# A change to a kernel

A Trainium2 kernel in raw Bass. Each change is traced through the code before it is run; then its result is given, and at the end why.

## The inputs

From the reference program:

~~~python
kernel_name = 'mk_prb_d1_jaxref_r8_d39e0a'
_drawn_inputs = setup_inputs
def setup_inputs(seed: int=0):
    np.random.seed(seed)
    _w = jnp.asarray
    def _L0_attn_setup():
        import jax, jax.numpy as jnp
        import numpy as np
        NUM_BUCKETS = 63
        def _rp_bucket(N):
            rel = jnp.arange(N)[None, :] - jnp.arange(N)[:, None]
            half = NUM_BUCKETS // 2
            return (jnp.clip(rel, -half, half) + half).astype(jnp.int32)
        key = jax.random.key(seed)
        ks = jax.random.split(key, 7)
        B, N, C, H = (4, 128, 128, 16)
        hd = C // H
        g = lambda k, shp, sc: jax.random.normal(k, shp, jnp.float32) * sc
        return {'x': g(ks[0], (B, N, C), 1.0), 'w_qkv': g(ks[1], (3 * C, C), C ** (-0.5)), 'w_proj': g(ks[2], (C, C), C ** (-0.5)), 'b_proj': jnp.zeros((C,), jnp.float32), 'rpe_q_table': g(ks[3], (H, hd, NUM_BUCKETS), 0.02), 'rpe_k_table': g(ks[4], (H, hd, NUM_BUCKETS), 0.02), 'rpe_v_table': g(ks[5], (H, NUM_BUCKETS, hd), 0.02)}
    _L0_attn_in = _L0_attn_setup()
    def _L0_ffn_setup():
        import jax, jax.numpy as jnp
        import numpy as np
        E = 64
        K = 6
        CAP = 64
        ROUTE_SCALE = 1.0
        key = jax.random.key(seed)
        ks = jax.random.split(key, 9)
        B, S, D, I = (2, 128, 128, 88)
        SI = 2 * I
        s = 0.02
        return {'x': jax.random.normal(ks[0], (B, S, D), jnp.float32), 'gate_w': jax.random.normal(ks[1], (E, D), jnp.float32) * s, 'gate_b': jnp.zeros((E,), jnp.float32), 'w1': jax.random.normal(ks[2], (E, I, D), jnp.float32) * s, 'w2': jax.random.normal(ks[3], (E, D, I), jnp.float32) * s, 'w3': jax.random.normal(ks[4], (E, I, D), jnp.float32) * s, 'ws1': jax.random.normal(ks[5], (SI, D), jnp.float32) * s, 'ws2': jax.random.normal(ks[6], (D, SI), jnp.float32) * s, 'ws3': jax.random.normal(ks[7], (SI, D), jnp.float32) * s}
    _L0_ffn_in = _L0_ffn_setup()
    _d = {'L0_attn_x': _L0_attn_in['x'], 'L0_attn_w_qkv': _L0_attn_in['w_qkv'], 'L0_attn_w_proj': _L0_attn_in['w_proj'], 'L0_attn_b_proj': _L0_attn_in['b_proj'], 'L0_attn_rpe_q_table': _L0_attn_in['rpe_q_table'], 'L0_attn_rpe_k_table': _L0_attn_in['rpe_k_table'], 'L0_attn_rpe_v_table': _L0_attn_in['rpe_v_table'], 'L0_ffn_gate_w': _L0_ffn_in['gate_w'], 'L0_ffn_gate_b': _L0_ffn_in['gate_b'], 'L0_ffn_w1': _L0_ffn_in['w1'], 'L0_ffn_w2': _L0_ffn_in['w2'], 'L0_ffn_w3': _L0_ffn_in['w3'], 'L0_ffn_ws1': _L0_ffn_in['ws1'], 'L0_ffn_ws2': _L0_ffn_in['ws2'], 'L0_ffn_ws3': _L0_ffn_in['ws3']}
    _x0 = _d['L0_attn_x']
    _d['L0_attn_x'] = jax.random.normal(jax.random.fold_in(jax.random.key(seed), 1), (4, 1024, 128), dtype=_x0.dtype)
    del _x0
    return _d
def setup_inputs(seed=0):
    import zlib
    import numpy as np
    out = dict(_drawn_inputs(seed))
    spreads = {'L0_attn_b_proj': (0.0, 0.367), 'L0_ffn_gate_b': (0.0, 0.8)}
    factors = {'L0_attn_rpe_q_table': 39.96,
     'L0_attn_rpe_k_table': 64.0,
     'L0_attn_rpe_v_table': 16.493,
     'L0_ffn_gate_w': 8.0,
     'L0_ffn_w1': 8.0,
     'L0_ffn_w2': 8.0,
     'L0_ffn_w3': 8.0,
     'L0_ffn_ws1': 8.0,
     'L0_ffn_ws2': 8.0,
     'L0_ffn_ws3': 8.0}
    for name, (base, spread) in spreads.items():
        noise = np.random.default_rng([zlib.crc32(name.encode()), seed]).standard_normal(out[name].shape)
        drawn = base * np.exp(spread * noise) if base else spread * noise
        out[name] = jnp.asarray(drawn.astype(out[name].dtype))
    for name, factor in factors.items():
        out[name] = (out[name] * factor).astype(out[name].dtype)
    return out
~~~

## The kernel

This version passes the check below. Parts that the changes do not touch are left out, as marked.

~~~python
from contextlib import ExitStack
import concourse.bass as bass
from concourse import mybir
F32 = mybir.dt.float32
BF16 = mybir.dt.bfloat16
I32 = mybir.dt.int32
ALU = mybir.AluOpType
ACT = mybir.ActivationFunctionType
AX = mybir.AxisListType
P = 128
COMBOS = 6
K_PART = [0, 0, 1, 1, 0, 2]
Q_PART = [0, 1, 0, 1, 2, 0]
TILE = 32
WIN = 3 * TILE
DIST = 4 * TILE - 1
ROW_M = 64
ROW_C = 67
ROW_K = 73
ROWS = 76
DROW = 1024 + 128
# ... lines 22 to 24 left out
def wait(eng, sem, value):
    if not isinstance(value, int) or value > 0:
        eng.wait_ge(sem, value)
# ... lines 28 to 33 left out
def value_kind(variant, s):
    if variant == 0:
        return 0
    if variant == 1:
# ... lines 38 to 45 stand in the diff
    G = T // 512
    H = 16
    HD = C // H
    HEADS = B * H
    NJ = N // P
    E = gate_b.shape[1]
    I = w1.shape[2]
    SC = float(HD) ** -0.5
    TOPK, CAP = 6, 64
# ... lines 55 to 57 left out
    with ctx:
        def sb(name, shape, dt=F32):
            return ctx.enter_context(nc.sbuf_tensor(name, shape, dt))
        def sem(name):
            return ctx.enter_context(nc.semaphore(name))
        def dram(name, shape, dt=F32):
            return nc.dram_tensor(name, shape, dt, kind="Internal").ap()
        q_stack = dram("q_stack", [H * HD, COMBOS, T], BF16)
# ... lines 66 to 72 stand in the diff
        dp_d = dram("dp_d", [DIST, DROW])
        xb_d = dram("xb_d", [E * CAP, C])
        yb_d = dram("yb_d", [E * CAP, C])
# ... lines 76 to 82 stand in the diff
        Qs = sb("Qs", [ROWS, 4, N], BF16)
        Ks = sb("Ks", [ROWS, 4, 2, N], BF16)
        Ksf = Ks[:, :, :, :].rearrange("p a b c -> p (a b c)")
        Qsf = Qs[:, :, :].rearrange("p a b -> p (a b)")
        tab = sb("tab", [ROWS, 4, 2, P], BF16)
        WT = sb("WT", [P, 4, NJ, WIN])
        Vst = sb("Vst", [P, 2, NJ, 8, 9])
        dq_e = sb("dq_e", [P, N])
        dq_s = sb("dq_s", [P, N])
        aj_e = sb("aj_e", [P, NJ, P])
        pa_s = sb("pa_s", [P, NJ, P])
        dp_e = sb("dp_e", [P, N])
        dp_s = sb("dp_s", [P, N])
# ... lines 96 to 99 left out
        ident = sb("ident", [P, P])
        zcol = sb("zcol", [P, 1])
# ... lines 102 to 104 left out
        yg = sb("yg", [P, TOPK, C])
# ... lines 106 to 108 left out
        ew2 = sb("ew2", [P, 2, 2 * C])
        exb = sb("exb", [P, 2, C])
        def cut(t, at, shape, dt=F32):
            n = 1
            for s in shape[1:]:
                n *= s
            w = n if dt == F32 else n // 2
            a = t[:, at:at + w]
            if dt != F32:
                a = a.bitcast(dt)
            names = " ".join("abcd"[:len(shape) - 1])
            kw = {"abcd"[k]: shape[k + 1] for k in range(len(shape) - 1)}
            return (a.rearrange(f"p ({names}) -> p {names}", **kw) if len(shape) > 2 else a), at + w
        at = 0
        LG, at = cut(PT, at, [P, NB, E])
        RB, at = cut(PT, at, [P, NB, E])
        RC, at = cut(PT, at, [P, NB, E])
        RD, at = cut(PT, at, [P, NB, E])
        ONf = ON[:, :, :].rearrange("p a b -> p (a b)")
        at = 0
        RV66, at = cut(ONf, at, [P, NB, E + 2])
        maskb, at = cut(ONf, at, [P, NB, E], BF16)
# ... lines 131 to 153 stand in the diff
        at = 0
        HG, at = cut(WTf, at, [P, 2, 512])
        wq_s, at = cut(WTf, at, [P, 3 * C + E])
        ws1_s, at = cut(WTf, at, [P, 2 * I])
        ws3_s, at = cut(WTf, at, [P, 2 * I])
        ws2_s, at = cut(WTf, at, [P, 2, C])
        bp_s, at = cut(WTf, at, [P, C])
        cqk, at = cut(WTf, at, [P, 2, 2 * H])
        st6, at = cut(WTf, at, [P, NB, 6])
        mean, at = cut(WTf, at, [P, NB])
# ... lines 164 to 189 stand in the diff
        xt_psum, xt_ready, qk_psum, qf_ready, kf_ready = (
            sem("xt_psum"), sem("xt_ready"), sem("qk_psum"), sem("qf_ready"), sem("kf_ready"))
        vg_psum, vg_copied = sem("vg_psum"), sem("vg_copied")
# ... lines 193 to 199 stand in the diff
            sem("route_max"), sem("route_exp"), sem("mask_ready"), sem("pos_psum"), sem("pos_read"),
            sem("idx_ready"), sem("wts_ready"))
        stack_in = [sem(f"stack_in{r}") for r in range(4)]
        wt_in = [sem(f"wt_in{r}") for r in range(4)]
# ... lines 204 to 207 left out
        dq_psum, dq_copied, dq_out, dq_in = sem("dq_psum"), sem("dq_copied"), sem("dq_out"), sem("dq_in")
        aj_psum, aj_copied, aj_out = sem("aj_psum"), sem("aj_copied"), sem("aj_out")
# ... lines 210 to 223 left out
        def iterations(eng, body):
# ... lines 225 to 230 left out
            with eng.Fori(HALF_LOOPS, LOOPS) as i:
                for r in range(4):
# ... lines 233 to 250 stand in the diff
            sp.dma_start(bp_s, b_proj.partition_broadcast(P)).then_inc(w_in, 16)
            sp.dma_start(gb_s, gate_b.partition_broadcast(P)).then_inc(w_in, 16)
# ... lines 253 to 264 stand in the diff
            sp.dma_start(dp_d[:, N:DROW], Z[0:DIST, 0:P]).then_inc(zeros_out, 16)
            sp.dma_start(pa_d.rearrange("(a p) n -> p a n", p=P), Z[:, :].rearrange("p (a n) -> p a n", n=P)).then_inc(zeros_out, 16)
            for n in range(E * CAP // 1024):
                sp.dma_start(xb_d[n * 1024:(n + 1) * 1024, :].rearrange("(p a) n -> p (a n)", p=P),
                             Z[:, :]).then_inc(zeros_out, 16)
            Zb = Z[0:H, :].bitcast(BF16)
# ... lines 271 to 298 stand in the diff
            def load_stacks(i, c):
                h, r = (4 * i + c) % HEADS, c % 4
                b, hh = batch_of(h), h % H
                tok = bass.ds(b * N, N)
                qs = q_stack.rearrange("(h d) n t -> h (d n) t", h=H)[bass.ds(hh, 1), :, tok].rearrange("a n t -> (a n) t")
                sp.dma_start(Qs[0:48, r, :], qs).then_inc(stack_in[r], 16)
                sp.dma_start(Qs[ROW_M:ROW_M + 9, r, :], q_far[bass.ds(hh, 1), :, tok].rearrange("a n t -> (a n) t")
                             ).then_inc(stack_in[r], 16)
                ks = k_stack.rearrange("(h d) n t -> h (d n) t", h=H)[bass.ds(hh, 1), :, tok].rearrange("a n t -> (a n) t")
                kf = k_far[bass.ds(hh, 1), :, tok].rearrange("a (v n) t -> n (a v) t", v=2)
                for v in range(2):
# ... lines 310 to 316 stand in the diff
            def window_out(c, i, part):
                h = 4 * i + c
                sp.wait_ge(s2_read, SLOTS * h + 8 * part + 8)
                wait(sp, pa_in, 16 * h)
                for s in range(4):
                    src = rows(PT[:, :], 0, PT[TILE * s:TILE * s + TILE, 0:1].ap)
                    base = PT[TILE * s:TILE * s + TILE, TILE * s + 4 * part * (N + P):TILE * s + 4 * part * (N + P) + WIN]
                    src = rows(base, base.offset, [list(base.ap[0]), [N + P, 4], [1, WIN]])
                    sp.dma_start(shear(s, 4 * part, 4 * part + 4, pa_d), src).then_inc(pa_out[part], 16)
# ... lines 326 to 333 stand in the diff
                if on(-1):
                    sp.wait_ge(pa_out[0], 64 * h)
                    sp.wait_ge(pa_out[1], 64 * h)
# ... lines 337 to 348 stand in the diff
                    sp.dma_start(aj_d.rearrange("(a p) n -> p a n", p=P), aj_e[:, :, :]).then_inc(aj_out, 16)
                    sp.wait_ge(aj_out, 16 * (h + 3))
                    wait(sp, s2_ready, SLOTS * (h - 1))
# ... lines 352 to 390 left out
            with sp.Fori(0, G) as g:
                sp.wait_ge(pj_add, g + 1)
                sp.dma_start(ov[:, bass.ds(g * 4, 4), :], X[:, bass.ds(g * 4, 4), :]).then_inc(stored, 16)
# ... lines 394 to 461 stand in the diff
                for k in range(TOPK):
# ... lines 463 to 485 left out
        @block.tensor
# ... lines 487 to 529 stand in the diff
                mm(PS[:, m, :], trib, maskb[:, 8 * m:8 * m + 8, :].rearrange("p a e -> p (a e)"), stop=False)
# ... lines 531 to 700 left out
        @block.scalar
# ... lines 702 to 725 stand in the diff
            act.wait_ge(wts_ready, 1)
            act.wait_ge(pads_set, 1)
# ... lines 728 to 775 left out
        def _(dve):
            n = [0]
            def step(ins):
# ... lines 779 to 785 stand in the diff
            for a in range(2):
                ins = dve.tensor_copy(TV[:, :, 4 * a:4 * a + 4, :].rearrange("p h v d -> p v h d"),
# ... lines 788 to 797 stand in the diff
            step(dve.tensor_tensor(tmpn[:, 1, :], tmpn[:, 0, :], tmpn[:, 0, :], ALU.mult))
# ... lines 799 to 803 left out
            dve.sem_inc(stats_ready, 1)
# ... lines 805 to 834 stand in the diff
                    src = PS[:, 3 + a, 0:384].rearrange("p (q n) -> p q n", q=2)
                    for q in range(2):
                        dve.tensor_copy(
                            VRf[:, bass.ds(g // 2, 1), bass.ds((g % 2) * 4 + 2 * a + q, 1), :, :].rearrange("p b j h d -> p (b j h) d"),
# ... lines 839 to 857 stand in the diff
            dve.wait_ge(vg_copied, G)
# ... lines 859 to 907 left out
            def iteration(i, c, peeled):
                h = 4 * i + c
                on = lambda m: (not peeled) or 0 <= c + m < HEADS
                for s in range(SLOTS):
# ... lines 912 to 933 left out
                    if s == 4 and on(0):
# ... lines 935 to 937 left out
                        dve.tensor_tensor(Vst[:, c % 2, :, :, 0:HD], v.unsqueeze(2).broadcast_to([P, NJ, 8, HD]),
                                          t.unsqueeze(1).broadcast_to([P, NJ, 8, HD]), ALU.add).then_inc(v_ready, 1)
                    if s == 6 and on(-2):
                        hh = h - 2
                        dve.wait_ge(fin_psum, h - 1)
# ... lines 943 to 949 stand in the diff
                    if s == 9 and on(2):
                        dve.wait_ge(aj_psum, h + 3)
                        wait(dve, aj_out, 16 * (h + 2))
# ... lines 953 to 988 left out
def kernel(**inputs):
# ... lines 990 to 993 left out
    H, HD, NBK = a["attn_rpe_q_table"].shape
    C = H * HD
    E, D = a["ffn_gate_w"].shape
    I = a["ffn_w1"].shape[1]
# ... lines 998 to 1006 stand in the diff
            t[h, :, 0, h] = table[h, :, lower]
# ... lines 1008 to 1017 stand in the diff
            k = value_kind(v, s)
# ... lines 1019 to 1025 left out
    arrays = {
        "x": a["attn_x"],
        "wqkvg": np.concatenate([wqkv.T, a["ffn_gate_w"].T], axis=1),
        "w_proj": a["attn_w_proj"].T,
# ... lines 1030 to 1037 stand in the diff
        "w1": a["ffn_w1"].transpose(2, 0, 1),
        "w3": a["ffn_w3"].transpose(2, 0, 1),
        "w2": a["ffn_w2"].transpose(2, 0, 1),
        "ws1": a["ffn_ws1"].T,
        "ws3": a["ffn_ws3"].T,
# ... lines 1043 to 1049 stand in the diff
    }
    nc = bacc.Bacc("TRN2", target_bir_lowering=False, num_devices=1)
    args, feed = [], {}
    for name, v in arrays.items():
        v = np.ascontiguousarray(v)
        feed[f"in_{name}"] = v
        args.append(nc.dram_tensor(f"in_{name}", v.shape, mybir.dt.from_np(v.dtype), kind="ExternalInput").ap())
# ... lines 1057 to 1060 left out
~~~

## The check

Each version is built for the chip and then run in the instruction-level simulator with its race detector on. The run must end, and the outputs must be finite and agree with the reference within bounds. A version can fail by a data race, a semaphore race, a deadlock, NaN or inf, wrong values, a read of memory that it has not written, or a refusal by the build. The simulator fills memory that was never written with NaN and refuses most reads of bytes that still belong to an earlier tile.

## Change 1, to the kernel above

~~~diff
--- before.py
+++ after.py
@@ -38,8 +38,8 @@
         return 1
     r = {2: -1, 3: 4}.get(variant, variant - 4)
     return None if abs(s - r) <= 1 else (0 if s < r else 1)
-def program(nc, x, wqkvg, w_proj, b_proj, rk_far, rq_far, rk_rows, rq_rows, rv_rows, rv_far,
-            gate_b, w1, w3, w2, ws1, ws3, ws2, ident_c, tri_c, part_c, kconst_c, vmask_c, slot_c, out):
+def program(nc, x, wqkvg, w_proj, b_proj, rk_far, rq_far, rk_dist, rq_dist, rv_rows, rv_far,
+            gate_b, w1, w3, w2, ws1, ws3, ws2, ident_c, tri_c, kconst_c, vmask_c, slot_c, out):
     B, N, C = x.shape
     T = B * N
     NB = T // P
@@ -66,7 +66,7 @@
         k_stack = dram("k_stack", [H * HD, COMBOS, T], BF16)
         q_far = dram("q_far", [H, 9, T], BF16)
         k_far = dram("k_far", [H, 6, T], BF16)
-        tab_stack = dram("tab_stack", [48, H, 2, P], BF16)
+        tab_stack = dram("tab_stack", [H * HD, COMBOS, 2, P], BF16)
         dq_d = dram("dq_d", [DIST, DROW])
         aj_d = dram("aj_d", [N, P])
         pa_d = dram("pa_d", [N, P])
@@ -76,7 +76,7 @@
         X = sb("X", [P, NB, C])
         XNA = sb("XNA", [P, NB, C])
         VR = sb("VR", [P, B, H, NJ, HD])
-        ON = sb("ON", [P, NB, C])
+        ON = sb("ON", [P, max(NB, 32), C])
         TV = sb("TV", [P, H, 8, HD])
         PT = sb("PT", [P, TILE + NJ * N + TILE])
         accm = sb("accm", [P, 2, N])
@@ -131,23 +131,24 @@
         assert at <= NB * C
         accf = accm[:, :, :].rearrange("p a b -> p (a b)")
         prevb, at = cut(accf, 0, [P, NB, E], BF16)
-        at = 0
-        XN, at = cut(accf, at, [P, 4, C])
-        XT, at = cut(accf, at, [P, 512])
+        pas = pa_s[:, :, :].rearrange("p a b -> p (a b)")
+        XN, at = cut(accf, 0, [P, 4, C])
+        XT, at = cut(accf, at, [P, 2, 512])
         QF, at = cut(accf, at, [P, 512])
-        KF, at = cut(accf, at, [P, 512])
-        at = 0
-        CF, at = cut(dq_e, at, [P, 512])
-        QR, at = cut(dq_e, at, [P, 512])
-        at = 0
-        KR, at = cut(dp_e, at, [P, 512])
-        CR, at = cut(dp_e, at, [P, 512])
-        at = 0
-        QP, at = cut(dq_s, at, [P, 3, 512], BF16)
-        at = 0
-        KP, at = cut(dp_s, at, [P, 3, 512], BF16)
-        pas = pa_s[:, :, :].rearrange("p a b -> p (a b)")
-        CP, at = cut(pas, 0, [P, 3, 512], BF16)
+        CF, QR = dq_e[:, 0:512], dq_e[:, 512:N]
+        KR, CR = dp_e[:, 0:512], dp_e[:, 512:N]
+        QP = [cut(dq_s, 0, [P, 3, 512], BF16)[0]]
+        KP = [cut(dp_s, 0, [P, 3, 512], BF16)[0]]
+        CP = [cut(pas, 0, [P, 3, 512], BF16)[0]]
+        fz = 0
+        QP1, fz = cut(ONf, fz, [P, 3, 512], BF16)
+        KP1, fz = cut(ONf, fz, [P, 3, 512], BF16)
+        CP1, fz = cut(ONf, fz, [P, 3, 512], BF16)
+        QP.append(QP1)
+        KP.append(KP1)
+        CP.append(CP1)
+        KF, fz = cut(ONf, fz, [P, 512])
+        Z, fz = cut(ONf, fz, [P, 1024])
         aje = aj_e[:, :, :].rearrange("p a b -> p (a b)")
         EX, at = cut(aje, 0, [P, 2, 512])
         WTf = WT[:, :, :, :].rearrange("p a b c -> p (a b c)")
@@ -164,26 +165,28 @@
         rstd, at = cut(WTf, at, [P, NB])
         tmpn, at = cut(WTf, at, [P, 2, NB])
         assert at <= 3072
-        Vf = Vst[:, :, :, :, :].rearrange("p a b c d -> p (a b c d)")
+        ygf = yg[:, :, :].rearrange("p a b -> p (a b)")
         at = 0
-        gb_s, at = cut(Vf, at, [P, E])
-        slot_s, at = cut(Vf, at, [P, E])
-        trib, at = cut(Vf, at, [P, P], BF16)
-        oneb, at = cut(Vf, at, [P, P], BF16)
-        rmax, at = cut(Vf, at, [P, NB])
-        rsum, at = cut(Vf, at, [P, NB])
-        top8, at = cut(Vf, at, [P, NB, 8])
-        assert at <= 1152
+        gb_s, at = cut(ygf, at, [P, E])
+        slot_s, at = cut(ygf, at, [P, E])
+        trib, at = cut(ygf, at, [P, P], BF16)
+        oneb, at = cut(ygf, at, [P, P], BF16)
+        rmax, at = cut(ygf, at, [P, NB])
+        rsum, at = cut(ygf, at, [P, NB])
+        top8, at = cut(ygf, at, [P, NB, 8])
+        assert at <= TOPK * C
         vm_s = dp_s[0:2, 0:8 * P]
         ewf = ew[:, :, :].rearrange("p a b -> p (a b)")
         rvf_s = ewf[0:2, 0:C]
-        part_s = sb("part_s", [48, 2, 3])
+        tres = exb
+        tprt, _ = cut(ew2[:, :, :].rearrange("p a b -> p (a b)"), 0, [P, 3, 2, P], BF16)
         PS = ctx.enter_context(nc.psum_tensor("PS", [P, 8, 512], F32))
         MISC = PS[:, 6:8, :].rearrange("p a b -> p (a b)")
         w_in, x_in, c_in, tabs_in = sem("w_in"), sem("x_in"), sem("c_in"), sem("tabs_in")
-        zero_set, one_set, zeros_out = sem("zero_set"), sem("one_set"), sem("zeros_out")
+        zero_set, one_set, zeros_out, zcol_set, k_zeroed = (
+            sem("zero_set"), sem("one_set"), sem("zeros_out"), sem("zcol_set"), sem("k_zeroed"))
         psum_zeroed, pads_set, kconst_in = sem("psum_zeroed"), sem("pads_set"), sem("kconst_in")
-        dve_step, pool_step, cut_step = sem("dve_step"), sem("pool_step"), sem("cut_step")
+        dve_step, cut_step, tab_step = sem("dve_step"), sem("cut_step"), sem("tab_step")
         bn_done, max_step, rden_ready = sem("bn_done"), sem("max_step"), sem("rden_ready")
         stats_ready, rstd_ready = sem("stats_ready"), sem("rstd_ready")
         xn_ready, xna_copied = sem("xn_ready"), sem("xna_copied")
@@ -193,7 +196,7 @@
         sh_psum, sh_exp, sh_ready, z_psum, z_added = (
             sem("sh_psum"), sem("sh_exp"), sem("sh_ready"), sem("z_psum"), sem("z_added"))
         c_psum, cf_ready, cqk_scaled = sem("c_psum"), sem("cf_ready"), sem("cqk_scaled")
-        q_cut, k_cut, c_cut, stacks_out = sem("q_cut"), sem("k_cut"), sem("c_cut"), sem("stacks_out")
+        q_cut, k_cut, c_cut, stacks_out = sem("q_cut"), sem("k_cut"), sem("c_cut"), [sem("stacks_out0"), sem("stacks_out1")]
         tv_psum, tv_ready, tabs_cut, tabs_out = (
             sem("tv_psum"), sem("tv_ready"), sem("tabs_cut"), sem("tabs_out"))
         route_max, route_exp, mask_ready, pos_psum, pos_read, idx_ready, wts_ready = (
@@ -233,18 +236,42 @@
                     body(i, 2 + r, False)
             for h in range(HEADS - 2, HEADS + 2):
                 body(0, h, True)
+        def groups(eng, body):
+            for g in range(2):
+                body(g, g % 2, 0)
+            with eng.Fori(1, max(1, G // 2 - 1)) as k:
+                for p in range(2):
+                    body(2 * k + p, p, k)
+            for g in range(max(2, G - 2), G):
+                body(g, g % 2, g // 2)
+        def after(g, n=1):
+            return not isinstance(g, int) or g + n < G
         def batch_of(h):
             b = h // H
             return b if isinstance(h, int) else nc.s_assert_within(
                 b, 0, B - 1, skip_runtime_bounds_check_because="the loops' heads are below HEADS")
         def rows(t, offset, pattern):
             return bass.AP(t.tensor, offset, pattern)
+        STORES = 16 * (3 + 3 + 4)
         ZEROS = 16 * (5 + E * CAP // 1024 + 3 * (T // 1024))
         block = ctx.enter_context(nc.Block())
         @block.sync
         def _(sp):
+            def parts_out(dst, src, part, sem_):
+                for n in range(0, COMBOS, 2):
+                    a, b = part[n], part[n + 1]
+                    s = src[:, a:a + 1, :].ap
+                    view = bass.AP(src.tensor, src[:, a:a + 1, :].offset,
+                                   [list(s[0]), [(b - a) * src.ap[1][0], 2], list(s[-1])])
+                    sp.dma_start(dst[:, n:n + 2, :], view).then_inc(sem_, 16)
+            xv = x.rearrange("b (j p) c -> p (b j) c", p=P)
+            for g in range(4):
+                n = NB // 4
+                sp.dma_start(X[:, n * g:n * g + n, :], xv[:, n * g:n * g + n, :]).then_inc(x_in, 16)
+            for dst, src in ((tres[:, 0, :], rk_dist), (tres[:, 1, :], rq_dist), (ident[:, :], ident_c)):
+                sp.dma_start(dst, src).then_inc(tabs_in, 16)
             for dst, src in ((wq_s, wqkvg), (ws1_s, ws1), (ws3_s, ws3), (wp[:, :], w_proj),
-                             (ident[:, :], ident_c), (cqk[:, 0, :], rk_far), (cqk[:, 1, :], rq_far)):
+                             (cqk[:, 0, :], rk_far), (cqk[:, 1, :], rq_far)):
                 sp.dma_start(dst, src).then_inc(w_in, 16)
             sp.dma_start(ws2_s[0:I], ws2.rearrange("c i d -> i c d")).then_inc(w_in, 16)
             sp.dma_start(RV[0:DIST, :, :], rv_rows).then_inc(w_in, 16)
@@ -253,12 +280,10 @@
             sp.dma_start(slot_s, slot_c.partition_broadcast(P)).then_inc(w_in, 16)
             sp.dma_start(vm_s, vmask_c).then_inc(w_in, 16)
             sp.dma_start(rvf_s, rv_far).then_inc(w_in, 16)
-            xv = x.rearrange("b (j p) c -> p (b j) c", p=P)
-            for g in range(4):
-                n = NB // 4
-                sp.dma_start(X[:, n * g:n * g + n, :], xv[:, n * g:n * g + n, :]).then_inc(x_in, 16)
+            sp.wait_ge(tabs_cut, 1)
+            parts_out(tab_stack[:, :, 0, :], tprt[:, :, 0, :], K_PART, tabs_out)
+            parts_out(tab_stack[:, :, 1, :], tprt[:, :, 1, :], Q_PART, tabs_out)
             sp.wait_ge(zero_set, 1)
-            Z = dp_e
             sp.dma_start(dq_d[:, 0:N], Z[0:DIST, :]).then_inc(zeros_out, 16)
             sp.dma_start(dq_d[:, N:DROW], Z[0:DIST, 0:P]).then_inc(zeros_out, 16)
             sp.dma_start(dp_d[:, 0:N], Z[0:DIST, :]).then_inc(zeros_out, 16)
@@ -271,28 +296,21 @@
             for n in range(3):
                 for m in range(T // 1024):
                     sp.dma_start(q_far[:, n, m * 1024:(m + 1) * 1024], Zb[:, 0:1024]).then_inc(zeros_out, 16)
-            sp.wait_ge(zeros_out, ZEROS)
-            with sp.Fori(0, G) as g:
+            def stores(g, p, k2):
                 tok = bass.ds(g * 512, 512)
                 sp.wait_ge(q_cut, g + 1)
-                for n, part in enumerate(Q_PART):
-                    sp.dma_start(q_stack[:, n, tok], QP[:, part, :]).then_inc(stacks_out, 16)
+                parts_out(q_stack[:, :, tok], QP[p], Q_PART, stacks_out[p])
                 sp.wait_ge(k_cut, g + 1)
-                for n, part in enumerate(K_PART):
-                    sp.dma_start(k_stack[:, n, tok], KP[:, part, :]).then_inc(stacks_out, 16)
+                parts_out(k_stack[:, :, tok], KP[p], K_PART, stacks_out[p])
                 sp.wait_ge(c_cut, g + 1)
-                for n in range(3):
-                    for m in range(2):
-                        sp.dma_start(q_far[:, 3 + 3 * m + n, tok],
-                                     CP[16 * m:16 * m + 16, n, :]).then_inc(stacks_out, 16)
-                        sp.dma_start(k_far[:, 3 * m + n, tok],
-                                     CP[32 + 16 * m:48 + 16 * m, n, :]).then_inc(stacks_out, 16)
-            sp.wait_ge(stacks_out, 24 * 16 * G)
-            sp.wait_ge(tabs_cut, 2)
-            for n, t in ((0, Ksf), (1, Qsf)):
-                sp.dma_start(tab_stack[:, :, n, :],
-                             t[0:48, 0:H * P].rearrange("p (h n) -> p h n", h=H)).then_inc(tabs_out, 16)
-            sp.wait_ge(tabs_out, 32)
+                for m in range(2):
+                    sp.dma_start(q_far[:, 3 + 3 * m:6 + 3 * m, tok], CP[p][16 * m:16 * m + 16, :, :]).then_inc(stacks_out[p], 16)
+                    sp.dma_start(k_far[:, 3 * m:3 * m + 3, tok], CP[p][32 + 16 * m:48 + 16 * m, :, :]).then_inc(stacks_out[p], 16)
+            groups(sp, stores)
+            sp.wait_ge(zeros_out, ZEROS)
+            for p in range(2):
+                sp.wait_ge(stacks_out[p], STORES * (G // 2))
+            sp.wait_ge(tabs_out, 96)
             sp.wait_ge(pads_set, 1)
             sp.wait_ge(kconst_in, 64)
             sp.wait_ge(wts_ready, 1)
@@ -310,7 +328,8 @@
                     sp.dma_start(Ks[0:48, r, v, :], ks).then_inc(stack_in[r], 16)
                 sp.dma_start(Ks[ROW_K:ROWS, r, :, :], kf).then_inc(stack_in[r], 16)
                 sp.dma_start(tab[0:48, r, :, :],
-                             tab_stack[:, bass.ds(hh, 1), :, :].rearrange("p a v n -> p (a v) n")).then_inc(stack_in[r], 16)
+                             tab_stack.rearrange("(h d) n v p -> h (d n) v p", h=H)[bass.ds(hh, 1), :, :, :].rearrange(
+                                 "a n v p -> (a n) v p")).then_inc(stack_in[r], 16)
             def shear(s, J0, J1, t):
                 return rows(t, (P * J0 + TILE * s) * P + TILE - 1,
                             [[P - 1, TILE], [P * P, J1 - J0], [1, WIN]])
@@ -326,8 +345,16 @@
             def iteration(i, c, peeled):
                 h = 4 * i + c
                 on = lambda n: (not peeled) or 0 <= c + n < HEADS
+                if on(2):
+                    sp.wait_ge(dq_copied, h + 3)
+                    wait(sp, dq_in, 16 * (h + 2))
+                    sp.dma_start(dq_d[:, 64:64 + N], dq_e[0:DIST, :]).then_inc(dq_out, 16)
                 if on(-1):
                     window_out(c - 1, i, 1)
+                if on(2):
+                    sp.wait_ge(dq_out, 16 * (h + 3))
+                    wait(sp, aj_psum, h + 2)
+                    sp.dma_start(dq_s[0:DIST, :], rows(dq_d, 1, [[DROW + 1, DIST], [1, N]])).then_inc(dq_in, 16)
                 if on(3):
                     wait(sp, s2_ready, SLOTS * h)
                     load_stacks(i, c + 3)
@@ -337,12 +364,6 @@
                     wait(sp, dp_psum, h - 1)
                     sp.dma_start(pa_s[:, :, :], pa_d.rearrange("(a p) n -> p a n", p=P)).then_inc(pa_in, 16)
                 if on(2):
-                    sp.wait_ge(dq_copied, h + 3)
-                    wait(sp, dq_in, 16 * (h + 2))
-                    sp.dma_start(dq_d[:, 64:64 + N], dq_e[0:DIST, :]).then_inc(dq_out, 16)
-                    sp.wait_ge(dq_out, 16 * (h + 3))
-                    wait(sp, aj_psum, h + 2)
-                    sp.dma_start(dq_s[0:DIST, :], rows(dq_d, 1, [[DROW + 1, DIST], [1, N]])).then_inc(dq_in, 16)
                     sp.wait_ge(aj_copied, h + 3)
                     if not peeled or c + 1 >= 0:
                         sp.wait_ge(wt_in[(c + 1) % 4], 64 * (i + (c + 1) // 4 + 1))
@@ -394,68 +415,38 @@
             sp.wait_ge(stored, 16 * G)
         @block.gpsimd
         def _(pool):
-            n = [0]
-            def step(ins):
-                n[0] += 1
-                ins.then_inc(pool_step, 1)
-                pool.wait_ge(pool_step, n[0])
-            pool.memset(dp_e[:, :], 0.0).then_inc(zero_set, 1)
+            pool.memset(Z, 0.0).then_inc(zero_set, 1)
             pool.dma_start(trib, tri_c).then_inc(c_in, 16)
-            pool.dma_start(part_s[:, :, :], part_c).then_inc(c_in, 16)
             pool.memset(oneb, 1.0).then_inc(one_set, 1)
-            pool.wait_ge(c_in, 32)
-            pool.wait_ge(zeros_out, ZEROS)
-            zero_row = zcol[:, :].broadcast_to([P, 512])
-            step(pool.memset(zcol[:, :], 0.0))
-            with pool.Fori(0, G) as g:
-                pool.wait_ge(xn_ready, g + 1)
-                pool.tensor_copy(XNA[:, bass.ds(g * 4, 4), :], XN).then_inc(xna_copied, 1)
-                for m, (F, R, Pt, rdy, done, np_) in enumerate(
-                        ((KF, KR, KP, kf_ready, k_cut, P), (CF, CR, CP, cf_ready, c_cut, 64))):
-                    def gstep(ins, k):
-                        ins.then_inc(cut_step, 1)
-                        pool.wait_ge(cut_step, g * 8 + (4 * m + k))
-                    pool.wait_ge(rdy, g + 1)
-                    pool.wait_ge(stacks_out, 24 * 16 * g)
-                    gstep(pool.tensor_tensor(Pt[0:np_, 0, :], F[0:np_, :], zero_row[0:np_, :], ALU.add), 1)
-                    gstep(pool.tensor_tensor(R[0:np_, :], F[0:np_, :], Pt[0:np_, 0, :], ALU.subtract), 2)
-                    gstep(pool.tensor_tensor(Pt[0:np_, 1, :], R[0:np_, :], zero_row[0:np_, :], ALU.add), 3)
-                    gstep(pool.tensor_tensor(R[0:np_, :], R[0:np_, :], Pt[0:np_, 1, :], ALU.subtract), 4)
-                    pool.tensor_tensor(Pt[0:np_, 2, :], R[0:np_, :], zero_row[0:np_, :], ALU.add).then_inc(done, 1)
-            res = Ksf[0:48, 4 * N:8 * N].bitcast(F32)
-            prt = Ksf[0:48, 2 * N:4 * N]
-            mul = Qsf[0:48, 2 * N:4 * N]
-            for m, (src, dst) in enumerate(((rk_rows, Ksf), (rq_rows, Qsf))):
-                part = dst[0:48, 0:H * P]
-                pool.dma_start(res, src).then_inc(tabs_in, 16)
-                pool.wait_ge(tabs_in, 16 * (m + 1))
-                if m == 1:
-                    step(pool.tensor_scalar(res, res, SC, None, ALU.mult))
-                step(pool.tensor_copy(prt, res))
-                step(pool.tensor_tensor(res, res, prt, ALU.subtract))
-                step(pool.tensor_scalar(part, prt, part_s[:, m, 0:1], None, ALU.mult))
-                for k in (1, 2):
-                    step(pool.tensor_copy(prt, res))
-                    if k == 1:
-                        step(pool.tensor_tensor(res, res, prt, ALU.subtract))
-                    step(pool.tensor_scalar(mul, prt, part_s[:, m, k:k + 1], None, ALU.mult))
-                    ins = pool.tensor_tensor(part, part, mul, ALU.add)
-                    if k == 1:
-                        step(ins)
-                ins.then_inc(tabs_cut, 1)
-                pool.wait_ge(tabs_cut, m + 1)
-            pool.wait_ge(tabs_out, 32)
-            pool.wait_ge(wts_ready, 1)
+            pool.memset(Ks[:, :, :, :], 0.0).then_inc(k_zeroed, 1)
+            pool.wait_ge(k_zeroed, 1)
+            for r in range(4):
+                pool.dma_start(Ks[ROW_M:ROW_K, r, :, :], kconst_c).then_inc(kconst_in, 16)
             pool.memset(Qs[:, :, :], 1.0)
             pool.memset(tab[:, :, :, :], 0.0)
             for J in range(2):
                 pool.memset(Vst[:, J, :, :, :], 1.0)
+            pool.memset(zcol[:, :], 0.0).then_inc(zcol_set, 1)
+            pool.wait_ge(zcol_set, 1)
+            zero_row = zcol[:, :].broadcast_to([P, 512])
+            pool.wait_ge(c_in, 16)
+            def group(g, p, k2):
+                pool.wait_ge(xn_ready, g + 1)
+                pool.tensor_copy(XNA[:, bass.ds(g * 4, 4), :], XN).then_inc(xna_copied, 1)
+                for m, (F, R, Pt, rdy, done, np_) in enumerate(
+                        ((KF, KR, KP[p], kf_ready, k_cut, P), (CF, CR, CP[p], cf_ready, c_cut, 64))):
+                    def gstep(ins, k):
+                        ins.then_inc(cut_step, 1)
+                        pool.wait_ge(cut_step, g * 6 + (3 * m + k))
+                    pool.wait_ge(rdy, g + 1)
+                    gstep(pool.tensor_tensor(R[0:np_, :], F[0:np_, :], Pt[0:np_, 0, :], ALU.subtract), 1)
+                    gstep(pool.tensor_tensor(Pt[0:np_, 1, :], R[0:np_, :], zero_row[0:np_, :], ALU.add), 2)
+                    gstep(pool.tensor_tensor(R[0:np_, :], R[0:np_, :], Pt[0:np_, 1, :], ALU.subtract), 3)
+                    pool.tensor_tensor(Pt[0:np_, 2, :], R[0:np_, :], zero_row[0:np_, :], ALU.add).then_inc(done, 1)
+            groups(pool, group)
+            pool.wait_ge(wts_ready, 1)
             pool.memset(PT[:, 0:TILE], 0.0)
-            pool.memset(PT[:, TILE + NJ * N:], 0.0)
-            pool.memset(Ks[:, :, :, :], 0.0).then_inc(pads_set, 1)
-            pool.wait_ge(pads_set, 1)
-            for r in range(4):
-                pool.dma_start(Ks[ROW_M:ROW_K, r, :, :], kconst_c).then_inc(kconst_in, 16)
+            pool.memset(PT[:, TILE + NJ * N:], 0.0).then_inc(pads_set, 1)
             pool.wait_ge(idx_ready, 1)
             pool.wait_ge(xna_copied, G)
             for blk in range(NB):
@@ -487,43 +478,53 @@
         def _(pe):
             def mm(o, l, r, start=True, stop=True):
                 return pe.matmul(o, l, r, start=start, stop=stop, skip_group_check=True)
-            pe.wait_ge(w_in, 16 * 14)
+            pe.wait_ge(w_in, 16 * 13)
+            pe.wait_ge(tabs_in, 48)
             for v in range(8):
                 ins = mm(PS[:, v // 4, (v % 4) * P:(v % 4 + 1) * P], vm_s[:, v * P:(v + 1) * P], rvf_s,
                          start=v % 4 == 0)
             ins.then_inc(tv_psum, 1)
             pe.wait_ge(tv_ready, 1)
             pe.wait_ge(cqk_scaled, 1)
-            with pe.Fori(0, G) as g:
+            def transposes(g):
                 pe.wait_ge(xn_ready, g + 1)
-                pe.wait_ge(z_added, g)
+                wait(pe, z_added, g - 1)
                 for q in range(4):
                     ins = pe.transpose(PS[:, 0, q * P:(q + 1) * P], XN[:, q, :], ident[:, :])
                 ins.then_inc(xt_psum, 1)
-                pe.wait_ge(xt_ready, g + 1)
-                pe.wait_ge(cf_ready, g)
-                mm(PS[:, 1, :], wq_s[:, 0:C], XT).then_inc(qk_psum, 1)
-                pe.wait_ge(sh_ready, 2 * g)
-                mm(PS[:, 2, :], wq_s[:, C:2 * C], XT).then_inc(qk_psum, 1)
-                pe.wait_ge(vg_copied, g)
-                for q in range(4):
-                    ins = mm(PS[:, 3 + q // 2, (q % 2) * 192:(q % 2) * 192 + 192], XT[:, q * P:(q + 1) * P],
-                             wq_s[:, 2 * C:3 * C + E], start=q % 2 == 0)
-                ins.then_inc(vg_psum, 1)
-                mm(PS[0:I, 5, :], ws1_s[:, 0:I], XT)
-                mm(PS[0:I, 6, :], ws3_s[:, 0:I], XT).then_inc(sh_psum, 1)
-                mm(PS[0:I, 7, :], ws1_s[:, I:2 * I], XT)
-                pe.wait_ge(kf_ready, g + 1)
-                mm(PS[0:I, 2, :], ws3_s[:, I:2 * I], XT).then_inc(sh_psum, 1)
-                pe.wait_ge(qf_ready, g + 1)
-                mm(PS[0:32, 1, :], cqk[:, 0, :], QF)
-                mm(PS[32:64, 1, :], cqk[:, 1, :], KF).then_inc(c_psum, 1)
+            def shared_out(g):
                 pe.wait_ge(sh_ready, 2 * g + 2)
                 for q in range(4):
                     for a in range(2):
                         ins = mm(PS[:, 0, q * P:(q + 1) * P], HG[0:I, a, q * P:(q + 1) * P], ws2_s[0:I, a, :],
                                  start=q == 0 and a == 0, stop=a == 1)
                 ins.then_inc(z_psum, 1)
+            def group(g, p, k2):
+                XTp = XT[:, p, :]
+                pe.wait_ge(xt_ready, g + 1)
+                wait(pe, cf_ready, g)
+                mm(PS[:, 1, :], wq_s[:, 0:C], XTp).then_inc(qk_psum, 1)
+                wait(pe, vg_copied, g)
+                for q in range(4):
+                    ins = mm(PS[:, 3 + q // 2, (q % 2) * 192:(q % 2) * 192 + 192], XT[:, p, q * P:(q + 1) * P],
+                             wq_s[:, 2 * C:3 * C + E], start=q % 2 == 0)
+                ins.then_inc(vg_psum, 1)
+                if not isinstance(g, int) or g > 0:
+                    shared_out(g - 1)
+                mm(PS[:, 2, :], wq_s[:, C:2 * C], XTp).then_inc(qk_psum, 1)
+                mm(PS[0:I, 5, :], ws1_s[:, 0:I], XTp)
+                mm(PS[0:I, 6, :], ws3_s[:, 0:I], XTp).then_inc(sh_psum, 1)
+                mm(PS[0:I, 7, :], ws1_s[:, I:2 * I], XTp)
+                pe.wait_ge(kf_ready, g + 1)
+                mm(PS[0:I, 2, :], ws3_s[:, I:2 * I], XTp).then_inc(sh_psum, 1)
+                if after(g):
+                    transposes(g + 1)
+                pe.wait_ge(qf_ready, g + 1)
+                mm(PS[0:32, 1, :], cqk[:, 0, :], QF)
+                mm(PS[32:64, 1, :], cqk[:, 1, :], KF).then_inc(c_psum, 1)
+            transposes(0)
+            groups(pe, group)
+            shared_out(G - 1)
             pe.wait_ge(mask_ready, 1)
             pe.wait_ge(z_added, G)
             for m in range(NB // 8):
@@ -702,24 +703,33 @@
         def _(act):
             act.wait_ge(stats_ready, 1)
             act.activation(rstd, rstd, ACT.Sqrt).then_inc(rstd_ready, 1)
-            with act.Fori(0, G) as g:
+            def columns(g, p):
                 act.wait_ge(xt_psum, g + 1)
-                act.wait_ge(sh_psum, 2 * g)
-                act.activation(XT, PS[:, 0, :], ACT.Copy).then_inc(xt_ready, 1)
+                wait(act, sh_psum, 2 * g - 2)
+                act.activation(XT[:, p, :], PS[:, 0, :], ACT.Copy).then_inc(xt_ready, 1)
+            def group(g, p, k2):
                 act.wait_ge(qk_psum, 2 * g + 1)
-                act.wait_ge(q_cut, g)
-                act.wait_ge(c_psum, g)
-                act.activation(QF, PS[:, 1, :], ACT.Copy, scale=SC).then_inc(qf_ready, 1)
+                wait(act, stacks_out[p], STORES * k2)
+                wait(act, q_cut, g)
+                wait(act, c_psum, g)
+                act.activation(QF, PS[:, 1, :], ACT.Copy, scale=SC)
+                act.activation(QP[p][:, 0, :], PS[:, 1, :], ACT.Copy, scale=SC).then_inc(qf_ready, 1)
                 act.wait_ge(qk_psum, 2 * g + 2)
-                act.wait_ge(k_cut, g)
-                act.activation(KF, PS[:, 2, :], ACT.Copy).then_inc(kf_ready, 1)
-                act.wait_ge(sh_ready, 2 * g)
+                wait(act, k_cut, g)
+                act.activation(KF, PS[:, 2, :], ACT.Copy)
+                act.activation(KP[p][:, 0, :], PS[:, 2, :], ACT.Copy).then_inc(kf_ready, 1)
+                wait(act, sh_ready, 2 * g)
                 for a in range(2):
                     act.wait_ge(sh_psum, 2 * g + a + 1)
                     act.activation(EX[0:I, a, :], PS[0:I, 5 + 2 * a, :], ACT.Exp, scale=-1.0).then_inc(sh_exp, 1)
+                if after(g):
+                    columns(g + 1, 1 - p)
                 act.wait_ge(c_psum, g + 1)
-                act.wait_ge(c_cut, g)
-                act.activation(CF[0:64, :], PS[0:64, 1, :], ACT.Copy).then_inc(cf_ready, 1)
+                wait(act, c_cut, g)
+                act.activation(CF[0:64, :], PS[0:64, 1, :], ACT.Copy)
+                act.activation(CP[p][0:64, 0, :], PS[0:64, 1, :], ACT.Copy).then_inc(cf_ready, 1)
+            columns(0, 0)
+            groups(act, group)
             act.wait_ge(route_max, 1)
             act.activation(RB[:, :, :].rearrange("p a e -> p (a e)"), RB[:, :, :].rearrange("p a e -> p (a e)"),
                            ACT.Exp).then_inc(route_exp, 1)
@@ -779,7 +789,13 @@
                 n[0] += 1
                 ins.then_inc(dve_step, 1)
                 dve.wait_ge(dve_step, n[0])
-            dve.wait_ge(w_in, 16 * 14)
+            dve.wait_ge(tabs_in, 48)
+            step(dve.tensor_scalar(tres[:, 1, :], tres[:, 1, :], SC, None, ALU.mult))
+            for k in range(2):
+                step(dve.tensor_copy(tprt[:, k, :, :], tres[:, :, :]))
+                step(dve.tensor_tensor(tres[:, :, :], tres[:, :, :], tprt[:, k, :, :], ALU.subtract))
+            dve.tensor_copy(tprt[:, 2, :, :], tres[:, :, :]).then_inc(tabs_cut, 1)
+            dve.wait_ge(w_in, 16 * 13)
             dve.tensor_copy(identb[:, :], ident[:, :])
             dve.tensor_scalar(cqk[:, 1, :], cqk[:, 1, :], SC, None, ALU.mult).then_inc(cqk_scaled, 1)
             dve.wait_ge(tv_psum, 1)
@@ -788,10 +804,10 @@
                                       PS[:, a, :].rearrange("p (v h d) -> p v h d", v=4, h=H))
             ins.then_inc(tv_ready, 1)
             dve.wait_ge(x_in, 64)
-            with dve.Fori(0, NB) as k:
-                dve.bn_stats(st6[:, bass.ds(k, 1), :].rearrange("p a s -> p (a s)"),
-                             X[:, bass.ds(k, 1), :].rearrange("p a c -> p (a c)")).then_inc(bn_done, 1)
-            dve.wait_ge(bn_done, NB)
+            for k in range(NB):
+                ins = dve.bn_stats(st6[:, k, :], X[:, k, :])
+            ins.then_inc(bn_done, 1)
+            dve.wait_ge(bn_done, 1)
             step(dve.tensor_copy(tmpn[:, 0, :], st6[:, :, 1]))
             step(dve.tensor_tensor(mean, tmpn[:, 0, :], st6[:, :, 4], ALU.add))
             step(dve.tensor_tensor(tmpn[:, 0, :], tmpn[:, 0, :], st6[:, :, 4], ALU.subtract))
@@ -805,30 +821,35 @@
             dve.wait_ge(rstd_ready, 1)
             step(dve.reciprocal(rstd, rstd))
             base = n[0]
-            PER = 10
-            with dve.Fori(0, G) as g:
+            def rows_of(g):
+                wait(dve, xt_psum, g)
+                wait(dve, xna_copied, g)
+                for q in range(4):
+                    ins = dve.tensor_scalar(XN[:, q, :], X[:, bass.ds(g * 4 + q, 1), :].rearrange("p a c -> p (a c)"),
+                                            mean[:, bass.ds(g * 4 + q, 1)], rstd[:, bass.ds(g * 4 + q, 1)],
+                                            ALU.subtract, ALU.mult)
+                ins.then_inc(xn_ready, 1)
+            def shared_add(g):
+                dve.wait_ge(z_psum, g + 1)
+                dve.tensor_tensor(X[:, bass.ds(g * 4, 4), :], X[:, bass.ds(g * 4, 4), :],
+                                  PS[:, 0, :].rearrange("p (q c) -> p q c", q=4), ALU.add).then_inc(z_added, 1)
+            PER = 9
+            def group(g, p, k2):
                 k = [0]
                 def gstep(ins):
                     k[0] += 1
                     ins.then_inc(dve_step, 1)
                     dve.wait_ge(dve_step, g * PER + (base + k[0]))
-                dve.wait_ge(xt_psum, g)
-                dve.wait_ge(xna_copied, g)
-                for q in range(4):
-                    ins = dve.tensor_scalar(XN[:, q, :], X[:, bass.ds(g * 4 + q, 1), :].rearrange("p a c -> p (a c)"),
-                                            mean[:, bass.ds(g * 4 + q, 1)], rstd[:, bass.ds(g * 4 + q, 1)],
-                                            ALU.subtract, ALU.mult)
-                ins.then_inc(xn_ready, 1)
+                if after(g):
+                    rows_of(g + 1)
                 dve.wait_ge(xn_ready, g + 1)
                 dve.tensor_tensor(X[:, bass.ds(g * 4, 4), :], X[:, bass.ds(g * 4, 4), :],
                                   bp_s[:, :].unsqueeze(1).broadcast_to([P, 4, C]), ALU.add)
                 dve.wait_ge(qf_ready, g + 1)
-                dve.wait_ge(stacks_out, 24 * 16 * g)
-                gstep(dve.tensor_copy(QP[:, 0, :], QF))
-                gstep(dve.tensor_tensor(QR, QF, QP[:, 0, :], ALU.subtract))
-                gstep(dve.tensor_copy(QP[:, 1, :], QR))
-                gstep(dve.tensor_tensor(QR, QR, QP[:, 1, :], ALU.subtract))
-                dve.tensor_copy(QP[:, 2, :], QR).then_inc(q_cut, 1)
+                gstep(dve.tensor_tensor(QR, QF, QP[p][:, 0, :], ALU.subtract))
+                gstep(dve.tensor_copy(QP[p][:, 1, :], QR))
+                gstep(dve.tensor_tensor(QR, QR, QP[p][:, 1, :], ALU.subtract))
+                dve.tensor_copy(QP[p][:, 2, :], QR).then_inc(q_cut, 1)
                 dve.wait_ge(vg_psum, g + 1)
                 VRf = VR[:, :, :, :, :].rearrange("p b h j d -> p b j h d")
                 for a in range(2):
@@ -839,19 +860,22 @@
                             src[:, q, 0:C].rearrange("p (h d) -> p h d", h=H))
                     ins = dve.tensor_copy(LG[:, bass.ds(g * 4 + 2 * a, 2), :], src[:, :, C:C + E])
                 ins.then_inc(vg_copied, 1)
+                if not isinstance(g, int) or g > 0:
+                    shared_add(g - 1)
                 for a in range(2):
                     dve.wait_ge(sh_exp, 2 * g + a + 1)
                     gstep(dve.tensor_scalar(EX[0:I, a, :], EX[0:I, a, :], 1.0, None, ALU.add))
                     gstep(dve.reciprocal(EX[0:I, a, :], EX[0:I, a, :]))
-                    if a == 0:
-                        dve.wait_ge(z_psum, g)
                     gstep(dve.tensor_tensor(EX[0:I, a, :], PS[0:I, 5 + 2 * a, :], EX[0:I, a, :], ALU.mult))
                     dve.tensor_tensor(HG[0:I, a, :], PS[0:I, 6 if a == 0 else 2, :], EX[0:I, a, :], ALU.mult).then_inc(sh_ready, 1)
-                dve.wait_ge(z_psum, g + 1)
-                dve.tensor_tensor(X[:, bass.ds(g * 4, 4), :], X[:, bass.ds(g * 4, 4), :],
-                                  PS[:, 0, :].rearrange("p (q c) -> p q c", q=4), ALU.add).then_inc(z_added, 1)
-            assert k[0] == PER
+                assert k[0] == PER
+            rows_of(0)
+            groups(dve, group)
+            shared_add(G - 1)
             n[0] = base + PER * G
+            dve.wait_ge(zeros_out, ZEROS)
+            for p in range(2):
+                dve.wait_ge(stacks_out[p], STORES * (G // 2))
             def over_e(a):
                 return a.unsqueeze(2).broadcast_to([P, NB, E])
             dve.wait_ge(z_added, G)
@@ -943,7 +967,7 @@
                         o = MISC[:, 0:128].rearrange("p (a b) -> p a b", a=NJ)
                         dve.reciprocal(rden[:, :], o[:, :, HD]).then_inc(rden_ready, 1)
                         dve.wait_ge(rden_ready, h - 1)
-                        dst = ON[:, :, :].rearrange("p (b j) (h d) -> p b h j d", b=B, h=H)[
+                        dst = ON[:, 0:NB, :].rearrange("p (b j) (h d) -> p b h j d", b=B, h=H)[
                             :, bass.ds(batch_of(hh), 1), bass.ds(hh % H, 1), :, :].rearrange("p b h j d -> p (b h j) d")
                         dve.tensor_tensor(dst, o[:, :, 0:HD], rden[:, :].unsqueeze(2).broadcast_to([P, NJ, HD]),
                                           ALU.mult).then_inc(on_ready, 1)
@@ -998,9 +1022,8 @@
     f32 = np.float32
     def by_distance(table, sign):
         return table[..., np.clip(sign * (np.arange(P) - (DIST // 2)), -31, 31) + 31]
-    def stack_rows(table, sign):
-        t = by_distance(table, sign).transpose(1, 0, 2)
-        return np.repeat(t, COMBOS, axis=0).reshape(COMBOS * HD, H * P)
+    def rows_by_distance(table, sign):
+        return by_distance(table, sign).reshape(C, P)
     def far(table, lower, upper):
         t = np.zeros((H, HD, 2, H), f32)
         for h in range(H):
@@ -1008,10 +1031,6 @@
             t[h, :, 1, h] = table[h, :, upper]
         return t.reshape(C, 2 * H)
     wqkv = a["attn_w_qkv"]
-    part = np.zeros((COMBOS * HD, 2, 3), f32)
-    for r in range(COMBOS * HD):
-        part[r, 0, K_PART[r % COMBOS]] = 1
-        part[r, 1, Q_PART[r % COMBOS]] = 1
     vmask = np.zeros((2, 8, P), f32)
     for v in range(8):
         for s in range(4):
@@ -1030,8 +1049,8 @@
         "b_proj": a["attn_b_proj"].reshape(1, C),
         "rk_far": far(a["attn_rpe_k_table"], 0, NBK - 1),
         "rq_far": far(a["attn_rpe_q_table"], NBK - 1, 0),
-        "rk_rows": stack_rows(a["attn_rpe_k_table"], -1),
-        "rq_rows": stack_rows(a["attn_rpe_q_table"], 1),
+        "rk_dist": rows_by_distance(a["attn_rpe_k_table"], -1),
+        "rq_dist": rows_by_distance(a["attn_rpe_q_table"], 1),
         "rv_rows": by_distance(a["attn_rpe_v_table"].transpose(0, 2, 1), -1).transpose(2, 0, 1)[:DIST],
         "rv_far": np.stack([a["attn_rpe_v_table"][:, 0].reshape(C), a["attn_rpe_v_table"][:, NBK - 1].reshape(C)]),
         "gate_b": a["ffn_gate_b"].reshape(1, E),
@@ -1043,7 +1062,6 @@
         "ws2": a["ffn_ws2"].T.reshape(2, I, D),
         "ident_c": np.eye(P, dtype=f32),
         "tri_c": np.triu(np.ones((P, P), f32), 1),
-        "part_c": part,
         "kconst_c": kc,
         "vmask_c": vmask.reshape(2, 8 * P),
         "slot_c": (np.arange(E) * 64 + 1).astype(f32).reshape(1, E),
~~~

### Trace

1. Hunks in order.
   - `value_kind`/`program`: `rk_rows`, `rq_rows` become `rk_dist`, `rq_dist`; `part_c` goes. `tab_stack` becomes `[H*HD, COMBOS, 2, P]`.
   - `ON` is `[P, max(NB, 32), C]`.
   - Aliases: `XT` doubled, `QP/KP/CP` are pairs, `KF` and `Z` move into `ONf`; routing constants move from `Vst` to `yg`; `tres` is `exb`, `tprt` lies in `ew2`.
   - Semaphores: `zcol_set`, `k_zeroed`, `tab_step` new, `pool_step` gone, `stacks_out` split by parity.
   - `groups` peels 0, 1 and the last two groups.
   - SP: loads reordered, paired stores `parts_out`, zeros waited later, table layout, `dq` work moved forward in `iteration`.
   - Pool: early memsets, shorter cuts, table cutting removed.
   - PE/ACT/DVE: transposes and shared output pipelined across groups in PSUM bank 0; ACT writes part 0.
   - DVE: table cut, unrolled `bn_stats`, late waits for zeros and stores.
   - Host: arrays by distance.

2. Sizes. T=4096, G=8, NB=32, so `ON` does not grow. `accf` has 2048 words: XN 512 + XT 1024 + QF 512 = 2048. `ONf` has 4096: three 768-word parts, KF 512, Z 1024, total 3840. `yg` has 768: 64+64+64+64+32+32+256 = 576. `tprt` needs 384 of 512. All fit.

3. Start counts. `w_in`: four weights, two `cqk`, `ws2`, RV, bias, gate bias, slot, vmask, rvf = 13, matching `16 * 13`. `tabs_in`: three loads = 48. `ident` moved to `tabs_in`; PE waits for 48 before transposing and DVE waits for it before `identb`. `tabs_out`: six transfers = 96.

4. Table values. Row `h*HD+d` holds the table by distance. DVE scales `tres[:, 1, :]` by SC, then rounds and subtracts twice with a `step` after each dependent operation; part 2 is the last residue. Stores place combo n with `K_PART` for v=0 and `Q_PART` for v=1. The load view `h (d n) v p` gives row `6d+n`, the order of the former `np.repeat`. The values match.

5. Can `parts_out` pick a wrong part? K pairs (0,0), (1,1), (0,2) give steps 0, 0, 2 parts. Q pairs (0,1), (0,1), (2,0) give 1, 1, -2 parts, the last starting at part 2. Dim 0 remains the partition; repeated source elements are allowed by the Trainium skill's DMA page, and destinations are distinct. Whether `bass.AP(src.tensor, ...)` keeps the bitcast BF16 type is not decided by a printed line; a lost type would be a build matter. This stays a small doubt.

6. Store counts. Each group issues 3+3+4=10 transfers, `STORES`=160. Group 0 waits for nothing, group 2 for 160 on parity 0, group 5 (k2=2) for 320 on parity 1, group 7 for 480. Can transfers of the current group meet that wait? They are issued after `q_cut` g+1, which follows `qf_ready` g+1, which follows the ACT wait. The value cannot exceed 160*k2 there, so the wait means every earlier store of that parity. Final totals are 640 each.

7. PE and bank 0. `transposes(0)` writes bank 0, ACT reads it into `XT[:, 0, :]`. In group g, `xt_ready` g+1 precedes `shared_out(g - 1)` on bank 0. `transposes(g + 1)` waits `z_added` at g, thus after `shared_add(g - 1)` read it. At g=0 that wait is skipped, with no shared result. After the last group, `shared_out(7)` is behind `xt_ready` 8 and `transposes(7)`, which waited `z_added` 6; has result 6 been read? In group 7 `shared_out(6)` itself writes bank 0, and `shared_add(6)` reads it.

8. Correction to step 7: no transpose occurs in group 7, so `z_added` 7 has to precede `shared_out(7)` by another path. `shared_out(7)` waits `sh_ready` 16, incremented by DVE in group 7 after `shared_add(6)` in program order; the gsteps between them include completion waits, and VectorE is strict FIFO. The same holds for general g, so bank 0 closes.

9. Other banks. Bank 1: the Q product waits `cf_ready` g; the c products wait `qf_ready` g+1, attached to ACT's second read. Bank 2: K product follows `shared_out(g - 1)`, which waited `sh_ready` 2g; the ws3 half waits `kf_ready` g+1, also on the second read. Banks 5, 6, 7 are covered by the same `sh_ready` 2g. Banks 3, 4 wait `vg_copied` g. No two engines meet unordered.

10. Buffers. `rows_of(g + 1)` waits `xt_psum` and `xna_copied` at g+1, so XN is free. `XT[1-p]` in `columns(g+1)` waits `sh_psum` 2g, the last product of group g-1 that reads XT. QF waits `q_cut` g and `c_psum` g; KF waits `k_cut` g after that. HG is rewritten after `z_psum` g in `shared_add(g - 1)`. KP[0] covers `vm_s`, whose reading matmuls precede `qk_psum`. Counters: DVE has 3+6=9 steps against `PER`=9; Pool has 3+3=6 against `g * 6`.

11. Can the front pipeline stall? At g=0 DVE needs `xt_psum` 1 and `xna_copied` 1; both need only XN 0. PE then needs `kf_ready`, then `xn_ready` 2, which DVE gives before waiting for anything later. ACT's `columns(1)` needs `xt_psum` 2, reached before PE needs `c_psum` consumers. A middle g=4 has the same shape, with `z_psum` 4 issued before `sh_psum` 9. At g=7 `after` drops both prefetches. It progresses.

12. Zeros. Z is in `ONf` 2816 to 3840, written by Pool before `zero_set`. Routing reuses that region after DVE waits `zeros_out` 336 and both `stacks_out`. KF's PE and Pool readers precede `c_cut`, hence SP's stores. Pool's scatter into `xb_d` lost its direct zeros wait, yet `idx_ready` comes from DVE past that wait. `q_far` zeros cover n=0..2, stores 3..8.

13. Pads. Ks memset finishes by `k_zeroed` before `kconst_c` loads; Qs and Vst are no longer scratch. `pads_set` is on the last Pool memset of PT, and SP waits it and `kconst_in` 64. `trib` is covered by `c_in` 16 before Pool's groups, then `c_cut`, SP, DVE, `mask_ready`. The users of `ew2`/`exb` in the expert stage are left out; SP waits `tabs_out` 96 before the attention loop.

14. Attention reorder. SP now waits `dq_copied` h+3 before `window_out` of h-1 and the `pa_s` load. A cycle exists if the dq product of h+2 sits behind a use of `pa_in` for h-1 on PE or its copier; those lines are left out. `aj_psum` h+2 belongs to the previous trip. The `dq_in`, `dq_out` guards moved along with their transfers.

15. Forecast: no printed line yields a fault. The riskiest new access is the last `shared_out` overwriting bank 0, closed by `pe.wait_ge(sh_ready, 2 * g + 2)` through DVE order. Remaining risks are a stall from the moved `dq_copied` wait and the type of the hand-built views. A pass is expected.

Verdict before the run: it passes the check (chance of passing: 74 in 100).

### Result

The version passed the check.

## Why change 1 passed

A near version failed with a semaphore race:

~~~text
SemaphoreRace: Activation (I-9854) waits for semaphore $140 stacks_out >= 160, which can be met by SP (I-102) (incremented it to 16), SP (I-103) (incremented it to 32), SP (I-104) (incremented it to 48), SP (I-106) (incremented it to 64), SP (I-107) (incremented it to 80), SP (I-108) (incremented it to 96), SP (I-110) (incremented it to 112), SP (I-111) (incremented it to 128), SP (I-112) (incremented it to 144), SP (I-113) (incremented it to 160) and also by SP (I-110) (incremented it to 112), SP (I-111) (incremented it to 128), SP (I-112) (incremented it to 144), SP (I-113) (incremented it to 160), SP (I-130) (incremented it to 176), SP (I-135) (incremented it to 192), SP (I-140) (incremen [cut]
~~~

From that version to this one (the hunks that bear on the fault; 7 others are left out):

~~~diff
--- before.py
+++ after.py
@@ -197,5 +197,5 @@
             sem("sh_psum"), sem("sh_exp"), sem("sh_ready"), sem("z_psum"), sem("z_added"))
         c_psum, cf_ready, cqk_scaled = sem("c_psum"), sem("cf_ready"), sem("cqk_scaled")
-        q_cut, k_cut, c_cut, stacks_out = sem("q_cut"), sem("k_cut"), sem("c_cut"), sem("stacks_out")
+        q_cut, k_cut, c_cut, stacks_out = sem("q_cut"), sem("k_cut"), sem("c_cut"), [sem("stacks_out0"), sem("stacks_out1")]
         tv_psum, tv_ready, tabs_cut, tabs_out = (
             sem("tv_psum"), sem("tv_ready"), sem("tabs_cut"), sem("tabs_out"))
@@ -238,10 +238,11 @@
                 body(0, h, True)
         def groups(eng, body):
-            body(0, 0)
-            if G > 2:
-                with eng.Fori(0, (G - 2) // 2) as k:
-                    body(2 * k + 1, 1)
-                    body(2 * k + 2, 0)
-            body(G - 1, 1)
+            for g in range(2):
+                body(g, g % 2, 0)
+            with eng.Fori(1, max(1, G // 2 - 1)) as k:
+                for p in range(2):
+                    body(2 * k + p, p, k)
+            for g in range(max(2, G - 2), G):
+                body(g, g % 2, g // 2)
         def after(g, n=1):
             return not isinstance(g, int) or g + n < G
@@ -296,17 +297,18 @@
                 for m in range(T // 1024):
                     sp.dma_start(q_far[:, n, m * 1024:(m + 1) * 1024], Zb[:, 0:1024]).then_inc(zeros_out, 16)
-            def stores(g, p):
+            def stores(g, p, k2):
                 tok = bass.ds(g * 512, 512)
                 sp.wait_ge(q_cut, g + 1)
-                parts_out(q_stack[:, :, tok], QP[p], Q_PART, stacks_out)
+                parts_out(q_stack[:, :, tok], QP[p], Q_PART, stacks_out[p])
                 sp.wait_ge(k_cut, g + 1)
-                parts_out(k_stack[:, :, tok], KP[p], K_PART, stacks_out)
+                parts_out(k_stack[:, :, tok], KP[p], K_PART, stacks_out[p])
                 sp.wait_ge(c_cut, g + 1)
                 for m in range(2):
-                    sp.dma_start(q_far[:, 3 + 3 * m:6 + 3 * m, tok], CP[p][16 * m:16 * m + 16, :, :]).then_inc(stacks_out, 16)
-                    sp.dma_start(k_far[:, 3 * m:3 * m + 3, tok], CP[p][32 + 16 * m:48 + 16 * m, :, :]).then_inc(stacks_out, 16)
+                    sp.dma_start(q_far[:, 3 + 3 * m:6 + 3 * m, tok], CP[p][16 * m:16 * m + 16, :, :]).then_inc(stacks_out[p], 16)
+                    sp.dma_start(k_far[:, 3 * m:3 * m + 3, tok], CP[p][32 + 16 * m:48 + 16 * m, :, :]).then_inc(stacks_out[p], 16)
             groups(sp, stores)
             sp.wait_ge(zeros_out, ZEROS)
-            sp.wait_ge(stacks_out, STORES * G)
+            for p in range(2):
+                sp.wait_ge(stacks_out[p], STORES * (G // 2))
             sp.wait_ge(tabs_out, 96)
             sp.wait_ge(pads_set, 1)
@@ -704,7 +708,7 @@
                 wait(act, sh_psum, 2 * g - 2)
                 act.activation(XT[:, p, :], PS[:, 0, :], ACT.Copy).then_inc(xt_ready, 1)
-            def group(g, p):
+            def group(g, p, k2):
                 act.wait_ge(qk_psum, 2 * g + 1)
-                wait(act, stacks_out, STORES * (g - 1))
+                wait(act, stacks_out[p], STORES * k2)
                 wait(act, q_cut, g)
                 wait(act, c_psum, g)
~~~

The easiest place to break is the reuse of `QP[p]`, `KP[p]` and `CP[p]` while SP still stores them. Each group issues 3+3+4 = 10 transfers, so `STORES` is 160. ACT waits `wait(act, stacks_out[p], STORES * k2)`. When it waits in group 2, parity 0 has only group 0's ten transfers. Group 2's own stores need `q_cut` 3, which follows `qf_ready` 3, set after this wait. So 160 means that all ten landed.

The near version had one `stacks_out` and `wait(act, stacks_out, STORES * (g - 1))`. In group 2 that is also 160, but group 1's stores could already be counting. The message says so: `stacks_out >= 160` can be met by SP I-102 to I-113, or by a set with I-130, I-135 and I-140 in place of some of the first ones. I-130 and its followers are likely group 1's. ACT could then rewrite `QP[0]` under a group 0 store.

The rule comes from the message and from the Trainium skill's DMA page: transfers in flight that share a semaphore can fill each other's count, so each slot in flight needs its own unless every increment which the awaited total does not count is ordered after the wait or after the increments that it counts. The two-parity peeling in `groups` makes `k2` count earlier groups of that parity. No chip run is shown; harm there is not run, but follows from that page.

The trace in hindsight. The forecast was right. Step 6 decided it: it counted 160 per group, tested whether the current group's stores could meet the wait, and closed that by `q_cut` after `qf_ready`. It did not spell out that one shared counter would fail.

Step 11 is false in "`after` drops both prefetches": `after(g)` guards three, `transposes`, `columns` and `rows_of`. The conclusion of progress is unaffected.

The pass settles in the checker two open doubts: the type of the `bass.AP(src.tensor, ...)` views in step 5, and the stall from the moved `dq_copied` wait in step 14, which rested on left-out lines. Step 12's `idx_ready` order and step 13's users of `ew2` and `exb` also rested on left-out lines.

To carry over. When DMA stores become double-buffered, check that each buffer slot has its own semaphore, or that every increment which the awaited total does not count is ordered after the wait or after the increments that it counts. A total lagging one group on a shared semaphore can be met by the newer group's transfers.
